# A change to a kernel

A Trainium2 kernel in Tile. Each change is traced through the code before it is run; then its result is given, and at the end why.

## The reference

~~~python
import numpy as np
import jax
import jax.numpy as jnp
def _softmax(x, axis=-1):
    return jax.nn.softmax(x, axis=axis)
def _gelu(x):
    return jax.nn.gelu(x, approximate=True)
def _silu(x):
    return jax.nn.silu(x)
def _sigmoid(x):
    return jax.nn.sigmoid(x)
def _layernorm(x, axis=-1, eps=1e-05):
    m = jnp.mean(x, axis=axis, keepdims=True)
    v = jnp.var(x, axis=axis, keepdims=True)
    return (x - m) / jnp.sqrt(v + eps)
def _scatter_add(tgt, idx, src, axis=0):
    return tgt.at[idx].add(src)
def _segment_sum(src, seg, n):
    return jax.ops.segment_sum(src, seg, n)
kernel_name = 'mk_xattn_ffn_d1_seqx_r4_3297f5'
def setup_inputs(seed: int=0):
    np.random.seed(seed)
    _w = jnp.asarray
    def _rec_inputs():
        import jax
        import jax.numpy as jnp
        _rk = jax.random.key(seed)
        x = 7.22e-05 + 1 * jax.random.normal(jax.random.fold_in(_rk, 1), (32, 256, 256), jnp.float32)
        _lenS = 256 - jax.random.randint(jax.random.fold_in(_rk, 7), (32,), 0, max(1, 256 // 4) + 1, jnp.int32)
        _lenS2 = 77 - jax.random.randint(jax.random.fold_in(_rk, 8), (32,), 0, max(1, 77 // 4) + 1, jnp.int32)
        _ctx_1024P = jax.random.normal(jax.random.fold_in(_rk, 11), (32, 16, 256), jnp.float32)
        _ctx_1024c = jax.random.dirichlet(jax.random.fold_in(_rk, 511), 0.3 * jnp.ones((16,), jnp.float32), (32, 77))
        _ctx_1024t = jnp.einsum('bsk,bkd->bsd', _ctx_1024c, _ctx_1024P)
        _ctx_1024t = _ctx_1024t * jax.lax.rsqrt(jnp.mean(jnp.square(_ctx_1024t)) + 1e-12) * 0.953939
        ctx_1024 = 4.13588e-05 + 0.999923 * (_ctx_1024t + 0.3 * jax.random.normal(jax.random.fold_in(_rk, 611), (32, 77, 256), jnp.float32))
        return (x, ctx_1024)
    x, ctx_1024 = _rec_inputs()
    def _L0_xattn_setup():
        import jax, jax.numpy as jnp
        import numpy as np
        B, T, D, H = (4, 512, 256, 8)
        HD = D // H
        def _heads(t):
            b, t_, _ = t.shape
            return t.reshape(b, t_, H, HD).transpose(0, 2, 1, 3)
        key = jax.random.key(seed)
        ks = jax.random.split(key, 10)
        s = 1.0 / np.sqrt(D)
        return {'x': jax.random.normal(ks[0], (B, T, D), jnp.float32), 'y': jax.random.normal(ks[1], (B, T, D), jnp.float32), 'Wq': jax.random.normal(ks[2], (D, D), jnp.float32) * s, 'bq': jnp.zeros((D,), jnp.float32), 'Wk': jax.random.normal(ks[3], (D, D), jnp.float32) * s, 'bk': jnp.zeros((D,), jnp.float32), 'Wv': jax.random.normal(ks[4], (D, D), jnp.float32) * s, 'bv': jnp.zeros((D,), jnp.float32), 'Wo': jax.random.normal(ks[5], (D, D), jnp.float32) * s, 'bo': jnp.zeros((D,), jnp.float32)}
    _L0_xattn_all = _L0_xattn_setup()
    _L0_xattn_in = {k: v for k, v in _L0_xattn_all.items() if k in ('Wq', 'bq', 'Wk', 'bk', 'Wv', 'bv', 'Wo', 'bo')}
    del _L0_xattn_all
    def _L0_ffn_setup():
        import jax, jax.numpy as jnp
        import numpy as np
        D_IN, D_HID = (256, 1024)
        def _ternary(key, shape):
            return jax.random.randint(key, shape, -1, 2).astype(jnp.float32)
        def _tlin(x, w, s):
            return jnp.einsum('bsi,oi->bso', x, w) * s
        key = jax.random.key(seed)
        ks = jax.random.split(key, 12)
        inv = lambda fan: 1.0 / np.sqrt(fan).astype(np.float32)
        return {'x': jax.random.normal(ks[0], (4, 512, D_IN), dtype=jnp.float32), 'w1_w': _ternary(ks[1], (D_HID, D_IN)), 'w1_s': jax.random.uniform(ks[2], (D_HID,), dtype=jnp.float32) * inv(D_IN), 'w2_w': _ternary(ks[3], (D_HID, D_IN)), 'w2_s': jax.random.uniform(ks[4], (D_HID,), dtype=jnp.float32) * inv(D_IN), 'h1_w': _ternary(ks[5], (D_HID, D_HID)), 'h1_s': jax.random.uniform(ks[6], (D_HID,), dtype=jnp.float32) * inv(D_HID), 'h2_w': _ternary(ks[7], (D_HID, D_HID)), 'h2_s': jax.random.uniform(ks[8], (D_HID,), dtype=jnp.float32) * inv(D_HID), 'w3_w': _ternary(ks[9], (D_IN, D_HID)), 'w3_s': jax.random.uniform(ks[10], (D_IN,), dtype=jnp.float32) * inv(D_HID)}
    _L0_ffn_all = _L0_ffn_setup()
    _L0_ffn_in = {k: v for k, v in _L0_ffn_all.items() if k in ('w1_w', 'w1_s', 'w2_w', 'w2_s', 'h1_w', 'h1_s', 'h2_w', 'h2_s', 'w3_w', 'w3_s')}
    del _L0_ffn_all
    return {'x': x, 'ctx_1024': ctx_1024, 'L0_xattn_Wq': _L0_xattn_in['Wq'], 'L0_xattn_bq': _L0_xattn_in['bq'], 'L0_xattn_Wk': _L0_xattn_in['Wk'], 'L0_xattn_bk': _L0_xattn_in['bk'], 'L0_xattn_Wv': _L0_xattn_in['Wv'], 'L0_xattn_bv': _L0_xattn_in['bv'], 'L0_xattn_Wo': _L0_xattn_in['Wo'], 'L0_xattn_bo': _L0_xattn_in['bo'], 'L0_ffn_w1_w': _L0_ffn_in['w1_w'], 'L0_ffn_w1_s': _L0_ffn_in['w1_s'], 'L0_ffn_w2_w': _L0_ffn_in['w2_w'], 'L0_ffn_w2_s': _L0_ffn_in['w2_s'], 'L0_ffn_h1_w': _L0_ffn_in['h1_w'], 'L0_ffn_h1_s': _L0_ffn_in['h1_s'], 'L0_ffn_h2_w': _L0_ffn_in['h2_w'], 'L0_ffn_h2_s': _L0_ffn_in['h2_s'], 'L0_ffn_w3_w': _L0_ffn_in['w3_w'], 'L0_ffn_w3_s': _L0_ffn_in['w3_s']}
def reference(x, ctx_1024, L0_xattn_Wq, L0_xattn_bq, L0_xattn_Wk, L0_xattn_bk, L0_xattn_Wv, L0_xattn_bv, L0_xattn_Wo, L0_xattn_bo, L0_ffn_w1_w, L0_ffn_w1_s, L0_ffn_w2_w, L0_ffn_w2_s, L0_ffn_h1_w, L0_ffn_h1_s, L0_ffn_h2_w, L0_ffn_h2_s, L0_ffn_w3_w, L0_ffn_w3_s):
    import jax
    import jax.numpy as jnp
    def _L0_xattn_ref(x, y, Wq, bq, Wk, bk, Wv, bv, Wo, bo):
        import jax, jax.numpy as jnp
        import numpy as np
        B, T, D, H = (4, 512, 256, 8)
        HD = D // H
        def _heads(t):
            b, t_, _ = t.shape
            return t.reshape(b, t_, H, HD).transpose(0, 2, 1, 3)
        Tq, Tk = (x.shape[1], y.shape[1])
        q = _heads(x @ Wq.T + bq)
        k = _heads(y @ Wk.T + bk)
        v = _heads(y @ Wv.T + bv)
        scale = 1.0 / np.sqrt(HD)
        logits = jnp.einsum('bhqd,bhkd->bhqk', q, k) * scale
        causal = jnp.triu(jnp.full((Tq, Tk), -jnp.inf, jnp.float32), k=1)
        logits = logits + causal
        attn = jax.nn.softmax(logits, axis=-1)
        ctx = jnp.einsum('bhqk,bhkd->bhqd', attn, v)
        ctx = ctx.transpose(0, 2, 1, 3).reshape(x.shape[0], Tq, D)
        out = ctx @ Wo.T + bo
        return out
    def _L0_ffn_ref(x, w1_w, w1_s, w2_w, w2_s, h1_w, h1_s, h2_w, h2_s, w3_w, w3_s):
        import jax, jax.numpy as jnp
        import numpy as np
        D_IN, D_HID = (256, 1024)
        def _ternary(key, shape):
            return jax.random.randint(key, shape, -1, 2).astype(jnp.float32)
        def _tlin(x, w, s):
            return jnp.einsum('bsi,oi->bso', x, w) * s
        h = jax.nn.silu(_tlin(x, w1_w, w1_s)) * _tlin(x, w2_w, w2_s)
        h = jax.nn.gelu(_tlin(h, h1_w, h1_s), approximate=False)
        h = jax.nn.gelu(_tlin(h, h2_w, h2_s), approximate=False)
        return _tlin(h, w3_w, w3_s)
    x = x + _L0_xattn_ref(_layernorm(x, axis=-1), ctx_1024, L0_xattn_Wq, L0_xattn_bq, L0_xattn_Wk, L0_xattn_bk, L0_xattn_Wv, L0_xattn_bv, L0_xattn_Wo, L0_xattn_bo)
    x = x + _L0_ffn_ref(_layernorm(x, axis=-1), L0_ffn_w1_w, L0_ffn_w1_s, L0_ffn_w2_w, L0_ffn_w2_s, L0_ffn_h1_w, L0_ffn_h1_s, L0_ffn_h2_w, L0_ffn_h2_s, L0_ffn_w3_w, L0_ffn_w3_s)
    return x
_drawn_inputs = setup_inputs
def setup_inputs(seed=0):
    import zlib
    import numpy as np
    out = dict(_drawn_inputs(seed))
    spreads = {'L0_xattn_bq': (0.0, 0.1),
     'L0_xattn_bk': (0.0, 0.1),
     'L0_xattn_bv': (0.0, 0.1),
     'L0_xattn_bo': (0.0, 0.1)}
    factors = {}
    for name, (base, spread) in spreads.items():
        noise = np.random.default_rng([zlib.crc32(name.encode()), seed]).standard_normal(out[name].shape)
        drawn = base * np.exp(spread * noise) if base else spread * noise
        out[name] = jnp.asarray(drawn.astype(out[name].dtype))
    for name, factor in factors.items():
        out[name] = (out[name] * factor).astype(out[name].dtype)
    return out
~~~

## The kernel

This version passes the check below.

~~~python
import numpy as np
from contextlib import ExitStack
import concourse.bass as bass
import concourse.tile as tile
from concourse import mybir
from concourse.masks import make_identity
F32 = mybir.dt.float32
F32R = mybir.dt.float32r
AF = mybir.ActivationFunctionType
ALU = mybir.AluOpType
AX = mybir.AxisListType
PSUM = bass.MemoryType.PSUM
DRAM = bass.MemoryType.DRAM
B, T, D, NKEY, H, HD, DH = 32, 256, 256, 77, 8, 32, 1024
P = 128
KT = B * NKEY
NQ = 7
NG = KT // NQ
HK = H * NKEY
HG = HK // 2
NC = 5
VC = (NG + P - 1) // P
NCHECK = 22
EPS = 1e-5
SCALE = 1.0 / float(np.sqrt(HD))
S1, S2, SH1, SH2, BQ, BK, BV = 0, 8, 16, 24, 32, 34, 36
PAIRS = [(0, 0), (1, 0), (2, 0), (2, 1), (3, 1), (4, 1)]
def value_pieces():
    out = []
    for h in range(H):
        at, end = h * NKEY, (h + 1) * NKEY
        while at < end:
            c = at // P
            n = min(end, (c + 1) * P) - at
            out.append((PAIRS.index((c, h // 4)), at - c * P, n, h, at - h * NKEY))
            at += n
    return out
def f32(ap):
    return ap.bitcast(F32)
def xattn_ffn(tc: tile.TileContext, x, yT, wqT, wkT, wvT, woT, w1T, w2T, h1T, h2T, w3T, vecs, rows, mask, out):
    nc = tc.nc
    whole = ExitStack()
    const = whole.enter_context(tc.tile_pool(name="const", bufs=1))
    dram = whole.enter_context(tc.tile_pool(name="dram", bufs=1, space=DRAM))
    ident = const.tile([P, P], F32, name="ident")
    make_identity(nc, ident)
    vec = const.tile([P, 38], F32, name="vec")
    nc.sync.dma_start(vec, vecs)
    row = const.tile([P, 2, D], F32, name="row")
    nhalf = const.tile([P, 2], F32, name="nhalf")
    nc.gpsimd.memset(nhalf, -0.5)
    ones = const.tile([P, P], F32, name="ones")
    nc.gpsimd.memset(ones, 1.0)
    inexact = const.tile([P, NCHECK], F32, name="inexact")
    nc.gpsimd.memset(inexact, 0.0)
    kd = dram.tile([P, 4, KT], F32, name="kd")
    vd = dram.tile([KT, 2, D], F32, name="vd")
    x1d = dram.tile([B * T, D], F32, name="x1d")
    sources = (("w1", w1T, 2, DH), ("w2", w2T, 2, DH), ("h1", h1T, 8, DH), ("h2", h2T, 8, DH), ("w3", w3T, 8, D))
    def row_stats(pool, src, name):
        st = pool.tile([P, 2, 6], F32, tag="st", name=f"st{name}")
        mv = pool.tile([P, 2, 2], F32, tag="mv", name=f"mv{name}")
        for t in range(2):
            nc.vector.bn_stats(st[:, t], src[:, t])
        for t in range(2):
            nc.vector.bn_aggr(mv[:, t], st[:, t])
        ve = pool.tile([P, 2], F32, tag="ve", name=f"ve{name}")
        nc.vector.tensor_scalar_add(ve, mv[:, :, 1], EPS)
        rs = pool.tile([P, 2], F32, tag="rs", name=f"rs{name}")
        nc.gpsimd.tensor_tensor(rs, ve, nhalf, ALU.pow)
        return mv, rs
    def norm_rows(pool, src, stats, name):
        mv, rs = stats
        xn = pool.tile([P, 2, D], F32, tag="xn", name=f"xn{name}")
        for t in range(2):
            nc.vector.tensor_scalar(xn[:, t], src[:, t], mv[:, t, 0:1], rs[:, t:t + 1], ALU.subtract, ALU.mult)
        return xn
    def fast_path():
        es = ExitStack()
        fast = es.enter_context(tc.tile_pool(name="fast", bufs=1))
        w1p = es.enter_context(tc.tile_pool(name="work1", bufs=1))
        w2p = es.enter_context(tc.tile_pool(name="work2", bufs=2))
        psf = es.enter_context(tc.tile_pool(name="psf", bufs=4, space=PSUM))
        psa = es.enter_context(tc.tile_pool(name="psa", bufs=2, space=PSUM))
        psb = es.enter_context(tc.tile_pool(name="psb", bufs=1, space=PSUM))
        def load_x(b):
            xt = w2p.tile([P, 2, D], F32, tag="x", name=f"x{b}")
            nc.sync.dma_start(xt, x[b * T:(b + 1) * T].rearrange("(t p) d -> p t d", p=P))
            return xt
        S = {b: {} for b in range(B)}
        def load_next_x(b):
            S[b]["x"] = load_x(b)
        msk = fast.tile([P, NKEY], F32, name="msk")
        kb = fast.tile([P, 2, 2, 4, NKEY], F32R, name="kb")
        vb = fast.tile([P, 6, 2, P], F32R, name="vb")
        pbs = [fast.tile([P, NC * P], F32, name=f"pb{i}") for i in range(2)]
        for t in (kb, vb):
            nc.gpsimd.memset(f32(t), 0.0)
        for t in pbs:
            nc.gpsimd.memset(t[:, HK:], 0.0)
        wf = {}
        for name, src, kk, n in sources:
            wf[name] = fast.tile([P, kk, n], F32R, name=name)
        chunks = [(name, src, k, max(1, 1024 // n), n) for name, src, kk, n in sources for k in range(0, kk, max(1, 1024 // n))]
        def load_w(i):
            name, src, k, step, n = chunks[i]
            nc.gpsimd.dma_start(wf[name][:, k:k + step], src[k * P:(k + step) * P].rearrange("(k p) n -> p k n", p=P))
        def load_ws(a, b):
            for i in range(a, b):
                load_w(i)
        def load_kv(b, at=None):
            keys = kd if at is None else krs[at].rearrange("p g s n -> p (g s) n").bitcast(F32)
            for j in range(4):
                r = slice(j * HD, (j + 1) * HD)
                nc.sync.dma_start(f32(kb[r, :, :, j].rearrange("p g s n -> p (g s) n")), keys[r, :, b * NKEY:(b + 1) * NKEY])
        def load_v(b, part=None):
            for (p, r0, n, h, k0) in value_pieces()[slice(None) if part is None else slice(3 * part, 3 * part + 3)]:
                nc.sync.dma_start(f32(vb[r0:r0 + n, p, :, (h % 4) * HD:(h % 4 + 1) * HD]), vd[b * NKEY + k0:b * NKEY + k0 + n, :, h * HD:(h + 1) * HD])
        def transpose_split(xn, name):
            ps = psa.tile([P, 2, T], F32, tag="a", name=f"pt{name}")
            for k in range(2):
                for t in range(2):
                    nc.tensor.transpose(ps[:, k, t * P:(t + 1) * P], xn[:, t, k * P:(k + 1) * P], ident)
            xr = w1p.tile([P, 2, 2, T], F32R, tag=f"xr{name[0]}", name=f"xr{name}")
            nc.scalar.copy(xr[:, 0], ps)
            nc.vector.tensor_sub(xr[:, 1], ps, f32(xr[:, 0]))
            return xr
        def biased_split(ps, col, tag, b):
            r = w1p.tile([P, 2, 2, T], F32R, tag=tag, name=f"{tag}{b}")
            for g in range(2):
                bias = vec[:, col + g:col + g + 1]
                nc.scalar.activation(r[:, 0, g], ps[:, g], AF.Identity, bias=bias)
                nc.vector.scalar_tensor_tensor(r[:, 1, g], ps[:, g], bias, f32(r[:, 0, g]), ALU.add, ALU.subtract)
            return r
        def a_stats(b):
            S[b]["st"] = row_stats(w1p, S[b]["x"], f"a{b}")
        def a_norm(b):
            xt = S[b]["x"]
            S[b]["xn"] = norm_rows(w1p, xt, S[b].pop("st"), f"a{b}")
            nc.gpsimd.tensor_tensor(xt, xt, row[:, 0:1].to_broadcast([P, 2, D]), ALU.add)
        def a_transpose(b):
            S[b]["xr"] = transpose_split(S[b].pop("xn"), f"a{b}")
        def a_query(b):
            xr = S[b].pop("xr")
            pq = psa.tile([P, 2, T], F32, tag="a", name=f"pq{b}")
            for g in range(2):
                n = 0
                for k in range(2):
                    for (a, c) in ((0, 0), (0, 1), (1, 0)):
                        nc.tensor.matmul(pq[:, g], lhsT=ws["wq"][:, a, k, g * P:(g + 1) * P], rhs=xr[:, c, k], start=n == 0, stop=n == 5)
                        n += 1
            S[b]["qr"] = biased_split(pq, BQ, "qr", b)
        def a_logits(b, t):
            qr = S[b]["qr"]
            tt = slice(t * P, (t + 1) * P)
            pl = psb.tile([P, 2, 512], F32, tag="b", name=f"pl{b}_{t}")
            for g in range(2):
                for n, (a, c) in enumerate(((0, 0), (0, 1), (1, 0))):
                    nc.tensor.matmul(pl[:, g, :HG], lhsT=qr[:, a, g, tt], rhs=kb[:, g, c].rearrange("p h n -> p (h n)"),
                                     start=n == 0, stop=n == 2)
            lv = pl[:, :, :HG].rearrange("p g (h n) -> p g h n", n=NKEY)
            s = w2p.tile([P, H, NKEY], F32, tag="s", name=f"s{b}_{t}")
            sv = s.rearrange("p (g h) n -> p g h n", g=2)
            mx = w2p.tile([P, H], F32, tag="mx", name=f"mx{b}_{t}")
            src = lv
            if t == 0:
                for g in range(2):
                    nc.vector.tensor_add(sv[:, g], lv[:, g], msk.unsqueeze(1).to_broadcast([P, 4, NKEY]))
                src = sv
            nc.vector.tensor_reduce(mx.rearrange("p (g h) -> p g h", g=2), src, AX.X, ALU.max)
            for g in range(2):
                nc.vector.tensor_sub(sv[:, g], src[:, g], mx[:, g * 4:(g + 1) * 4].unsqueeze(2).to_broadcast([P, 4, NKEY]))
            S[b][f"s{t}"] = s
        def a_softmax(b, t):
            s = S[b].pop(f"s{t}")
            nc.scalar.activation(s, s, AF.Exp, scale=SCALE)
            sm = w2p.tile([P, H], F32, tag="sm", name=f"sm{b}_{t}")
            nc.vector.tensor_reduce(sm, s, AX.X, ALU.add)
            nc.vector.reciprocal(sm, sm)
            nc.vector.tensor_mul(pbs[t][:, :HK].rearrange("p (h n) -> p h n", n=NKEY), s, sm.unsqueeze(2).to_broadcast([P, H, NKEY]))
        def a_probs(b, t):
            if t == 0:
                S[b]["pr"] = w1p.tile([P, 2, NC, T], F32R, tag="pr", name=f"pr{b}")
            pr = S[b]["pr"]
            tt = slice(t * P, (t + 1) * P)
            pp = psb.tile([P, 8, P], F32, tag="b", name=f"pp{b}_{t}")
            for c in range(NC):
                nc.tensor.transpose(pp[:, c], pbs[t][:, c * P:(c + 1) * P], ident)
            nc.scalar.copy(pr[:, 0, :, tt], pp[:, :NC])
            nc.vector.tensor_sub(pr[:, 1, :, tt], pp[:, :NC], f32(pr[:, 0, :, tt]))
        def a_values(b):
            pr = S[b].pop("pr")
            pc = psa.tile([P, 2, T], F32, tag="a", name=f"pc{b}")
            for g in range(2):
                n = 0
                for p, (c, gg) in enumerate(PAIRS):
                    if gg != g:
                        continue
                    for (a, e) in ((0, 0), (0, 1), (1, 0)):
                        nc.tensor.matmul(pc[:, g], lhsT=vb[:, p, a], rhs=pr[:, e, c], start=n == 0, stop=n == 8)
                        n += 1
            S[b]["cr"] = biased_split(pc, BV, "cr", b)
        def a_output(b):
            cr, xt = S[b].pop("cr"), S[b].pop("x")
            po = psa.tile([P, 2, D], F32, tag="a", name=f"po{b}")
            for t in range(2):
                n = 0
                for g in range(2):
                    for (a, c) in ((0, 0), (0, 1), (1, 0)):
                        nc.tensor.matmul(po[:, t], lhsT=cr[:, a, g, t * P:(t + 1) * P], rhs=ws["wo"][:, c, g], start=n == 0, stop=n == 5)
                        n += 1
            x1 = w2p.tile([P, 2, D], F32, tag="x1", name=f"x1_{b}")
            nc.vector.tensor_add(x1, po, xt)
            nc.sync.dma_start(x1d[b * T:(b + 1) * T].rearrange("(t p) d -> p t d", p=P), x1)
            S[b]["x1"] = x1
            S[b]["st"] = row_stats(w1p, x1, f"f{b}")
        def a_norm2(b):
            S[b]["xn"] = norm_rows(w1p, S[b]["x1"], S[b].pop("st"), f"f{b}")
        def a_transpose2(b):
            S[b]["x2r"] = transpose_split(S[b].pop("xn"), f"f{b}")
        kvs = ExitStack()
        kvw = kvs.enter_context(tc.tile_pool(name="kvw", bufs=1))
        kvy = kvs.enter_context(tc.tile_pool(name="kvy", bufs=2))
        kv = kvs.enter_context(tc.tile_pool(name="kv", bufs=2))
        y012 = w1p.tile([P, 3, 2, NG], F32, tag="pr", name="y012")
        y3 = w1p.tile([P, 2, NG], F32, tag="cr", name="y3")
        y4 = w1p.tile([P, 2, NG], F32, tag="xrf", name="y4")
        y56 = kvw.tile([P, 2, 2, NG], F32, name="y56")
        stage = [y012[:, 0], y012[:, 1], y012[:, 2], y3, y4, y56[:, 0], y56[:, 1]]
        def load_y(q):
            nc.sync.dma_start(stage[q], yT[:, q * NG:(q + 1) * NG].rearrange("(k p) n -> p k n", p=P))
        def split_y(q):
            yr = yrs[q] = kvy.tile([P, 2, 2, NG], F32R, tag="yr", name=f"yr{q}")
            nc.scalar.copy(yr[:, 0], stage[q])
            (nc.vector if q == 0 else nc.gpsimd).tensor_tensor(yr[:, 1], stage[q], f32(yr[:, 0]), ALU.subtract)
        yrs, krs, ws, wss = {}, {}, {}, {}
        load_y(0)
        def load_weight(name):
            src, tag = {"wk": (wkT, "s"), "wv": (wvT, "s"), "wq": (wqT, "x1"), "wo": (woT, "x1")}[name]
            st = wss[name] = w2p.tile([P, 2, D], F32, tag=tag, name=f"st_{name}")
            nc.sync.dma_start(st, src.rearrange("(k p) n -> p k n", p=P))
        def split_weight(name):
            pool, st = fast if name in ("wq", "wo") else kvw, wss.pop(name)
            w = ws[name] = pool.tile([P, 2, 2, D], F32R, name=name)
            nc.scalar.copy(w[:, 0], st)
            nc.vector.tensor_sub(w[:, 1], st, f32(w[:, 0]))
        load_weight("wk")
        load_weight("wv")
        S[0]["x"] = load_x(0)
        load_weight("wq")
        load_y(1)
        nc.sync.dma_start(row, rows.rearrange("p (a d) -> p a d", a=2))
        nc.sync.dma_start(msk, mask)
        S[1]["x"] = load_x(1)
        for q in range(2, NQ):
            load_y(q)
        load_weight("wo")
        split_weight("wk")
        split_y(0)
        split_weight("wv")
        wk, wv = ws["wk"], ws["wv"]
        a_stats(0)
        split_weight("wq")
        def project(q):
            yr = yrs.pop(q)
            if q + 1 < NQ:
                split_y(q + 1)
            if q < 4:
                load_ws(3 * q, 3 * q + 3)
            kr = krs[q] = kv.tile([P, 2, 2, NG], F32R, tag="kr", name=f"kr{q}")
            for g in range(2):
                pk = psf.tile([P, 512], F32, tag="f", name=f"pk{q}_{g}")
                n = 0
                for k in range(2):
                    for (a, b) in ((0, 0), (0, 1), (1, 0)):
                        nc.tensor.matmul(pk[:, :NG], lhsT=wk[:, a, k, g * P:(g + 1) * P], rhs=yr[:, b, k],
                                         start=n == 0, stop=n == 5)
                        n += 1
                bk = vec[:, BK + g:BK + g + 1]
                nc.scalar.activation(kr[:, g, 0], pk[:, :NG], AF.Identity, bias=bk)
                nc.vector.scalar_tensor_tensor(kr[:, g, 1], pk[:, :NG], bk, f32(kr[:, g, 0]), ALU.add, ALU.subtract)
            yield
            nc.sync.dma_start(kd[:, :, q * NG:(q + 1) * NG], f32(kr.rearrange("p g s n -> p (g s) n")))
            vr = kv.tile([P, VC, 2, D], F32R, tag="vr", name=f"vr{q}")
            for i in range(VC):
                n0, n1 = i * P, min((i + 1) * P, NG)
                rows_ = n1 - n0
                pv = psf.tile([P, 512], F32, tag="f", name=f"pv{q}_{i}")
                n = 0
                for k in range(2):
                    for (a, b) in ((0, 0), (0, 1), (1, 0)):
                        nc.tensor.matmul(pv[:rows_, :D], lhsT=yr[:, a, k, n0:n1], rhs=wv[:, b, k], start=n == 0, stop=n == 5)
                        n += 1
                nc.scalar.copy(vr[:rows_, i, 0], pv[:rows_, :D])
                nc.vector.tensor_sub(vr[:rows_, i, 1], pv[:rows_, :D], f32(vr[:rows_, i, 0]))
                if i >= VC - 2:
                    c0, c1 = (0, VC - 1) if i == VC - 2 else (VC - 1, VC)
                    nc.sync.dma_start(vd[q * NG + c0 * P:q * NG + n1].rearrange("(c p) s d -> p c s d", p=min(P, n1 - c0 * P)),
                                      f32(vr[:min(P, n1 - c0 * P), c0:c1]))
            yield
        first = {
            1: [(a_norm, 0), (a_transpose, 0), (load_kv, 0, 0), (a_stats, 1)],
            2: [(a_query, 0)],
            3: [(a_norm, 1), (a_logits, 0, 0), (load_v, 0, 0)],
            4: [(a_logits, 0, 1), (a_transpose, 1)],
            5: [(a_softmax, 0, 0), (a_softmax, 0, 1), (load_v, 0, 1), (load_v, 0, 2)],
            6: [(a_query, 1), (split_weight, None, "wo"), (load_v, 0, 3)],
            7: [(a_probs, 0, 0)],
            8: [(a_probs, 0, 1)],
            9: [(a_values, 0), (load_kv, 1)],
            11: [(a_output, 0), (load_next_x, 2)],
            12: [(a_norm2, 0), (a_logits, 1, 0)],
            13: [(a_transpose2, 0)],
            14: [(a_stats, 2), (load_ws, None, 12, NCHECK)],
        }
        def keys_values():
            for q in range(NQ):
                yield from project(q)
        for _ in run_steps(keys_values(), 0, first, B):
            pass
        kvs.close()
        ffa = es.enter_context(tc.tile_pool(name="ffa", bufs=1))
        ff2 = es.enter_context(tc.tile_pool(name="ff2", bufs=2))
        ffp = es.enter_context(tc.tile_pool(name="ff1", bufs=1))
        def split(h, tag, b, copy=nc.scalar.copy):
            r = (ffa if tag[1] == "A" else ffp).tile([P, 2, 2, T], F32R, tag=tag, name=f"{tag}_{b}")
            copy(r[:, 0], h)
            nc.vector.tensor_sub(r[:, 1], h, f32(r[:, 0]))
            return r
        def group(ps, w, m, acts, ks, nk):
            for k in ks:
                for e in range(2):
                    nc.tensor.matmul(ps, lhsT=w[:, k, m * P:(m + 1) * P], rhs=acts(e, k), start=k == 0 and e == 0, stop=k == nk - 1 and e == 1)
        def hidden(b, name, w, sv, acts):
            outs, ps = [], {}
            def finish(mm):
                h = ff2.tile([P, 2, T], F32, tag="h", name=f"h{name}{b}_{mm}")
                for i in range(2):
                    m = 2 * mm + i
                    nc.scalar.activation(h[:, i], ps[mm][:, i], AF.Gelu, scale=vec[:, sv + m:sv + m + 1])
                outs.append(split(h, f"r{name}{mm}", b))
            for mm in range(2):
                ps[mm] = psf.tile([P, 2, T], F32, tag="f", name=f"p{name}{b}_{mm}")
                group(ps[mm][:, 0], w, 2 * mm, acts, range(6), 8)
            for mm in range(2):
                group(ps[mm][:, 0], w, 2 * mm, acts, range(6, 8), 8)
            yield
            for mm in range(4):
                if mm not in ps:
                    ps[mm] = psf.tile([P, 2, T], F32, tag="f", name=f"p{name}{b}_{mm}")
                    group(ps[mm][:, 0], w, 2 * mm, acts, range(8), 8)
                    yield
                group(ps[mm][:, 1], w, 2 * mm + 1, acts, range(8), 8)
                finish(mm)
                yield
            return outs
        def ffn(b):
            x1, x2r = S[b].pop("x1"), S[b].pop("x2r")
            a1 = []
            for mm in range(4):
                pg = psf.tile([P, 2, T], F32, tag="f", name=f"pg{b}_{mm}")
                pu = psf.tile([P, 2, T], F32, tag="f", name=f"pu{b}_{mm}")
                for i in range(2):
                    group(pg[:, i], wf["w1"], 2 * mm + i, lambda e, k: x2r[:, e, k], range(2), 2)
                for i in range(2):
                    group(pu[:, i], wf["w2"], 2 * mm + i, lambda e, k: x2r[:, e, k], range(2), 2)
                sg = ff2.tile([P, 2, T], F32, tag="sg", name=f"sg{b}_{mm}")
                h = ff2.tile([P, 2, T], F32, tag="h", name=f"h0{b}_{mm}")
                for i in range(2):
                    m = 2 * mm + i
                    nc.scalar.activation(sg[:, i], pg[:, i], AF.Silu, scale=vec[:, S1 + m:S1 + m + 1])
                    nc.vector.scalar_tensor_tensor(h[:, i], pu[:, i], vec[:, S2 + m:S2 + m + 1], sg[:, i], ALU.mult, ALU.mult)
                a1.append(split(h, f"rA{mm}", b, nc.vector.tensor_copy))
                yield
            a2 = yield from hidden(b, "B", wf["h1"], SH1, lambda e, k: a1[k // 2][:, e, k % 2])
            a3 = yield from hidden(b, "A", wf["h2"], SH2, lambda e, k: a2[k // 2][:, e, k % 2])
            ps = [psf.tile([P, D], F32, tag="f", name=f"po3{b}_{t}") for t in range(2)]
            for ks in (range(6), range(6, 8)):
                for t in range(2):
                    for k in ks:
                        for e in range(2):
                            nc.tensor.matmul(ps[t], lhsT=a3[k // 2][:, e, k % 2, t * P:(t + 1) * P], rhs=wf["w3"][:, k],
                                             start=k == 0 and e == 0, stop=k == 7 and e == 1)
            o = ffp.tile([P, 2, D], F32, tag="o", name=f"o{b}")
            for t in range(2):
                nc.vector.tensor_mul(o[:, t], ps[t], row[:, 1])
            nc.gpsimd.tensor_tensor(o, o, x1, ALU.add)
            nc.sync.dma_start(out[b * T:(b + 1) * T].rearrange("(t p) d -> p t d", p=P), o)
            yield
        def load_check(i):
            name, src, k, step, n = chunks[i]
            wt = S["wt"] = ffp.tile([P, step, n], F32, tag="wt", name=f"wt{i}")
            nc.sync.dma_start(wt, src[k * P:(k + step) * P].rearrange("(k p) n -> p k n", p=P))
        def check_weights(i):
            name, src, k, step, n = chunks[i]
            wt = S.pop("wt")
            ne = ffp.tile([P, step, n], mybir.dt.bfloat16, tag="ne", name=f"ne{i}")
            nc.vector.scalar_tensor_tensor(ne, wt, 1.0, f32(wf[name][:, k:k + step]), ALU.mult, ALU.not_equal,
                                           accum_out=inexact[:, i:i + 1])
        hooks = {
            0: [(a_logits, 1, 1), (load_kv, 2)],
            2: [(a_transpose, 2)],
            4: [(a_query, 2), (a_softmax, 1, 0), (a_softmax, 1, 1)],
            8: [(a_probs, 1, 0)],
            10: [(a_probs, 1, 1)],
            11: [(a_values, 1), (load_v, 2)],
            14: [(a_output, 1), (a_norm2, 1), (load_next_x, 3)],
            17: [(a_transpose2, 1), (a_stats, 3)],
            18: [(a_norm, 3), (a_logits, 2, 0)],
        }
        for b in range(B):
            for i, _ in enumerate(run_steps(ffn(b), b, hooks, B)):
                if b == 0 and i == 0:
                    a_norm(2)
                    load_v(1)
                if b < len(chunks) and i in (5, 12):
                    (load_check if i == 5 else check_weights)(b)
        es.close()
    def general_path():
        with tc.tile_pool(name="flag", bufs=1) as fp, tc.tile_pool(name="flagp", bufs=1, space=PSUM) as fps:
            part = fp.tile([P, 1], F32, name="part")
            nc.vector.tensor_reduce(part, inexact, AX.X, ALU.add)
            total = fps.tile([P, 1], F32, name="total")
            nc.tensor.matmul(total[:1], lhsT=part, rhs=ones[:, 0:1], start=True, stop=True)
            count = fp.tile([1, 1], mybir.dt.int32, name="count")
            nc.vector.tensor_copy(count, total[:1])
            found = nc.values_load(count[0:1, 0:1], min_val=0, max_val=2 * DH * (D + DH) + D * DH)
        with tc.If(found > 0):
            es = ExitStack()
            gw = es.enter_context(tc.tile_pool(name="gw", bufs=1))
            ga = es.enter_context(tc.tile_pool(name="ga", bufs=1))
            gs = es.enter_context(tc.tile_pool(name="gs", bufs=2))
            gp = es.enter_context(tc.tile_pool(name="gp", bufs=2, space=PSUM))
            wg = {}
            for name, src, kk, n in sources:
                wg[name] = gw.tile([P, kk, n], F32, name=f"g{name}")
                nc.sync.dma_start(wg[name], src.rearrange("(k p) n -> p k n", p=P))
            with tc.For_i(0, B * T, T) as at:
                x1 = gs.tile([P, 2, D], F32, name="gx1")
                nc.sync.dma_start(x1, x1d[bass.ds(at, T)].rearrange("(t p) d -> p t d", p=P))
                xn = norm_rows(gs, x1, row_stats(gs, x1, "g"), "g")
                ps = gp.tile([P, 2, T], F32, tag="t", name="gt")
                for k in range(2):
                    for t in range(2):
                        nc.tensor.transpose(ps[:, k, t * P:(t + 1) * P], xn[:, t, k * P:(k + 1) * P], ident)
                x2 = ga.tile([P, 2, T], F32, name="gx2")
                nc.vector.tensor_copy(x2, ps)
                def product(w, acts, m, nk, tag):
                    p = gp.tile([P, T], F32, tag=tag, name=f"g{tag}")
                    for k in range(nk):
                        nc.tensor.matmul(p, lhsT=w[:, k, m * P:(m + 1) * P], rhs=acts[:, k], start=k == 0, stop=k == nk - 1)
                    return p
                acts = ga.tile([P, 8, T], F32, name="gh0")
                for m in range(8):
                    pg = product(wg["w1"], x2, m, 2, "g")
                    pu = product(wg["w2"], x2, m, 2, "u")
                    sg = gs.tile([P, T], F32, name="gsg")
                    nc.scalar.activation(sg, pg, AF.Silu, scale=vec[:, S1 + m:S1 + m + 1])
                    nc.vector.scalar_tensor_tensor(acts[:, m], pu, vec[:, S2 + m:S2 + m + 1], sg, ALU.mult, ALU.mult)
                for name, sv in (("h1", SH1), ("h2", SH2)):
                    nxt = ga.tile([P, 8, T], F32, name=f"gh{name}")
                    for m in range(8):
                        p = product(wg[name], acts, m, 8, "g")
                        nc.scalar.activation(nxt[:, m], p, AF.Gelu, scale=vec[:, sv + m:sv + m + 1])
                    acts = nxt
                o = gs.tile([P, 2, D], F32, name="go")
                for t in range(2):
                    p = gp.tile([P, D], F32, tag="u", name="gu")
                    for k in range(8):
                        nc.tensor.matmul(p, lhsT=acts[:, k, t * P:(t + 1) * P], rhs=wg["w3"][:, k], start=k == 0, stop=k == 7)
                    nc.vector.tensor_mul(o[:, t], p, row[:, 1])
                nc.vector.tensor_add(o, o, x1)
                nc.sync.dma_start(out[bass.ds(at, T)].rearrange("(t p) d -> p t d", p=P), o)
            es.close()
    with tc.manual_schedule():
        fast_path()
    general_path()
    whole.close()
def run_steps(units, b, hooks, nb):
    i = 0
    while True:
        for f, d, *args in hooks.get(i, ()):
            if d is None:
                f(*args)
            elif b + d < nb:
                f(b + d, *args)
        try:
            next(units)
        except StopIteration:
            return
        yield
        i += 1
_INS = ["x", "yT", "wqT", "wkT", "wvT", "woT", "w1T", "w2T", "h1T", "h2T", "w3T", "vecs", "rows", "mask"]
def kernel(x, ctx_1024, L0_xattn_Wq, L0_xattn_bq, L0_xattn_Wk, L0_xattn_bk, L0_xattn_Wv, L0_xattn_bv,
           L0_xattn_Wo, L0_xattn_bo, L0_ffn_w1_w, L0_ffn_w1_s, L0_ffn_w2_w, L0_ffn_w2_s, L0_ffn_h1_w,
           L0_ffn_h1_s, L0_ffn_h2_w, L0_ffn_h2_s, L0_ffn_w3_w, L0_ffn_w3_s):
    import concourse.bacc as bacc
    from concourse.bass_utils import run_bass_kernel_spmd
    c = np.ascontiguousarray
    tr = lambda w: c(np.asarray(w).T)
    col = lambda v: np.asarray(v).reshape(-1, P).T
    q, j = np.arange(P)[:, None], np.arange(NKEY)[None, :]
    arrays = {
        "x": c(np.asarray(x).reshape(B * T, D)),
        "yT": tr(np.asarray(ctx_1024).reshape(KT, D)),
        "wqT": tr(L0_xattn_Wq), "wkT": tr(L0_xattn_Wk), "wvT": tr(L0_xattn_Wv), "woT": tr(L0_xattn_Wo),
        "w1T": tr(L0_ffn_w1_w), "w2T": tr(L0_ffn_w2_w), "h1T": tr(L0_ffn_h1_w), "h2T": tr(L0_ffn_h2_w), "w3T": tr(L0_ffn_w3_w),
        "vecs": c(np.concatenate([col(v) for v in (L0_ffn_w1_s, L0_ffn_w2_s, L0_ffn_h1_s, L0_ffn_h2_s,
                                                   L0_xattn_bq, L0_xattn_bk, L0_xattn_bv)], axis=1)),
        "rows": c(np.broadcast_to(np.concatenate([np.asarray(L0_xattn_bo), np.asarray(L0_ffn_w3_s)])[None], (P, 2 * D))),
        "mask": np.where(j <= q, 0.0, -1e38).astype(np.float32),
    }
    nc = bacc.Bacc("TRN2", target_bir_lowering=False, num_devices=1)
    args = [nc.dram_tensor(f"in_{n}", arrays[n].shape, mybir.dt.from_np(arrays[n].dtype), kind="ExternalInput").ap() for n in _INS]
    args.append(nc.dram_tensor("out_0", (B * T, D), F32, kind="ExternalOutput").ap())
    with tile.TileContext(nc) as tc:
        xattn_ffn(tc, *args)
    r = run_bass_kernel_spmd(nc, [{f"in_{n}": arrays[n] for n in _INS}], core_ids=[0])
    return r.results[0]["out_0"].reshape(B, T, D)
~~~

## The check

Each version is built for the chip and then run in the instruction-level simulator with its race detector on. The run must end, and the outputs must be finite and agree with the reference within bounds. A version can fail by a data race, a semaphore race, a deadlock, NaN or inf, wrong values, a read of memory that it has not written, or a refusal by the build. The simulator fills memory that was never written with NaN and refuses most reads of bytes that still belong to an earlier tile. Tile gives a tile its slot at its first write; tiles of one tag take their slots in the order in which the code first writes them, while other ready work may be reordered; a deadlock over slots is found when the kernel is built. The race detector takes semaphore waits and drains, with what follows from them, as order. Queue order serves between TensorE's matmuls and transposes, except in the row-tile case below; on another engine it does not order a compute instruction's write after an earlier compute instruction's read, whatever the distance. It also counts as data races, when nothing orders them, two engines on one PSUM bank and 32-partition quadrant, reads included; two matmuls from different row tiles of one tiling mode into one bank and quadrant; and two Pool instructions in which different Q7 cores both read or both write the same 16 partitions, the cores being counted from each operand's start partition. A wait on an engine's compute instruction covers its earlier compute instructions. Most reads of SBUF or PSUM bytes last written under another tensor's name are refused, padding included.

## Change 1, to the kernel above

~~~diff
--- before.py
+++ after.py
@@ -37,7 +37,7 @@
     return out
 def f32(ap):
     return ap.bitcast(F32)
-def xattn_ffn(tc: tile.TileContext, x, yT, wqT, wkT, wvT, woT, w1T, w2T, h1T, h2T, w3T, vecs, rows, mask, out):
+def xattn_ffn(tc: tile.TileContext, x, xT, yT, wqT, wkT, wvT, woT, w1T, w2T, h1T, h2T, w3T, vecs, rows, mask, out):
     nc = tc.nc
     whole = ExitStack()
     const = whole.enter_context(tc.tile_pool(name="const", bufs=1))
@@ -56,6 +56,7 @@
     kd = dram.tile([P, 4, KT], F32, name="kd")
     vd = dram.tile([KT, 2, D], F32, name="vd")
     x1d = dram.tile([B * T, D], F32, name="x1d")
+    std = dram.tile([B, 2, P, 2], F32, name="std")
     sources = (("w1", w1T, 2, DH), ("w2", w2T, 2, DH), ("h1", h1T, 8, DH), ("h2", h2T, 8, DH), ("w3", w3T, 8, D))
     def row_stats(pool, src, name):
         st = pool.tile([P, 2, 6], F32, tag="st", name=f"st{name}")
@@ -66,14 +67,12 @@
             nc.vector.bn_aggr(mv[:, t], st[:, t])
         ve = pool.tile([P, 2], F32, tag="ve", name=f"ve{name}")
         nc.vector.tensor_scalar_add(ve, mv[:, :, 1], EPS)
-        rs = pool.tile([P, 2], F32, tag="rs", name=f"rs{name}")
-        nc.gpsimd.tensor_tensor(rs, ve, nhalf, ALU.pow)
-        return mv, rs
-    def norm_rows(pool, src, stats, name):
-        mv, rs = stats
+        nc.gpsimd.tensor_tensor(mv[:, :, 1], ve, nhalf, ALU.pow)
+        return mv
+    def norm_rows(pool, src, mv, name):
         xn = pool.tile([P, 2, D], F32, tag="xn", name=f"xn{name}")
         for t in range(2):
-            nc.vector.tensor_scalar(xn[:, t], src[:, t], mv[:, t, 0:1], rs[:, t:t + 1], ALU.subtract, ALU.mult)
+            nc.vector.tensor_scalar(xn[:, t], src[:, t], mv[:, t, 0:1], mv[:, t, 1:2], ALU.subtract, ALU.mult)
         return xn
     def fast_path():
         es = ExitStack()
@@ -91,7 +90,7 @@
         def load_next_x(b):
             S[b]["x"] = load_x(b)
         msk = fast.tile([P, NKEY], F32, name="msk")
-        kb = fast.tile([P, 2, 2, 4, NKEY], F32R, name="kb")
+        kb = fast.tile([P, 2, 2, 2, 2, NKEY], F32R, name="kb")
         vb = fast.tile([P, 6, 2, P], F32R, name="vb")
         pbs = [fast.tile([P, NC * P], F32, name=f"pb{i}") for i in range(2)]
         for t in (kb, vb):
@@ -110,20 +109,18 @@
                 load_w(i)
         def load_kv(b, at=None):
             keys = kd if at is None else krs[at].rearrange("p g s n -> p (g s) n").bitcast(F32)
+            keys = keys[:, :, b * NKEY:(b + 1) * NKEY]
             for j in range(4):
-                r = slice(j * HD, (j + 1) * HD)
-                nc.sync.dma_start(f32(kb[r, :, :, j].rearrange("p g s n -> p (g s) n")), keys[r, :, b * NKEY:(b + 1) * NKEY])
+                r, i = slice(j * HD, (j + 1) * HD), (j ^ 2) * HD
+                nc.sync.dma_start(f32(kb[r, j // 2, :, :, j % 2].rearrange("p g s n -> p (g s) n")), keys[r])
+                nc.sync.dma_start(f32(kb[i:i + HD, j // 2, :, 0, j % 2]), keys[r, 0::2])
         def load_v(b, part=None):
             for (p, r0, n, h, k0) in value_pieces()[slice(None) if part is None else slice(3 * part, 3 * part + 3)]:
                 nc.sync.dma_start(f32(vb[r0:r0 + n, p, :, (h % 4) * HD:(h % 4 + 1) * HD]), vd[b * NKEY + k0:b * NKEY + k0 + n, :, h * HD:(h + 1) * HD])
-        def transpose_split(xn, name):
-            ps = psa.tile([P, 2, T], F32, tag="a", name=f"pt{name}")
-            for k in range(2):
-                for t in range(2):
-                    nc.tensor.transpose(ps[:, k, t * P:(t + 1) * P], xn[:, t, k * P:(k + 1) * P], ident)
-            xr = w1p.tile([P, 2, 2, T], F32R, tag=f"xr{name[0]}", name=f"xr{name}")
-            nc.scalar.copy(xr[:, 0], ps)
-            nc.vector.tensor_sub(xr[:, 1], ps, f32(xr[:, 0]))
+        def split_rows(src, tag, name):
+            xr = w1p.tile([P, 2, 2, T], F32R, tag=tag, name=name)
+            nc.scalar.copy(xr[:, 0], src)
+            nc.vector.tensor_sub(xr[:, 1], src, f32(xr[:, 0]))
             return xr
         def biased_split(ps, col, tag, b):
             r = w1p.tile([P, 2, 2, T], F32R, tag=tag, name=f"{tag}{b}")
@@ -133,13 +130,20 @@
                 nc.vector.scalar_tensor_tensor(r[:, 1, g], ps[:, g], bias, f32(r[:, 0, g]), ALU.add, ALU.subtract)
             return r
         def a_stats(b):
-            S[b]["st"] = row_stats(w1p, S[b]["x"], f"a{b}")
+            st = row_stats(w1p, S[b]["x"], f"a{b}")
+            nc.sync.dma_start(std[b].rearrange("t p w -> p t w"), st)
+            bc = S[b]["bc"] = w1p.tile([P, 2, T], F32, tag="bc", name=f"bc{b}")
+            nc.sync.dma_start(bc.rearrange("p w n -> p (w n)"), std[b].rearrange("t p w -> (t p w)").unsqueeze(0).to_broadcast([P, 2 * T]))
+            xt = S[b]["xt"] = w1p.tile([P, 2, T], F32, tag="xt", name=f"xt{b}")
+            nc.sync.dma_start(xt, xT[:, b * T:(b + 1) * T].rearrange("(k p) n -> p k n", p=P))
         def a_norm(b):
-            xt = S[b]["x"]
-            S[b]["xn"] = norm_rows(w1p, xt, S[b].pop("st"), f"a{b}")
-            nc.gpsimd.tensor_tensor(xt, xt, row[:, 0:1].to_broadcast([P, 2, D]), ALU.add)
-        def a_transpose(b):
-            S[b]["xr"] = transpose_split(S[b].pop("xn"), f"a{b}")
+            xt = S[b]["xt"]
+            bc = S[b].pop("bc").rearrange("p w n -> p (w n)").rearrange("p (n w) -> p w n", w=2)
+            for w, op in enumerate((ALU.subtract, ALU.mult)):
+                nc.vector.tensor_tensor(xt, xt, bc[:, w].unsqueeze(1).to_broadcast([P, 2, T]), op)
+            nc.gpsimd.tensor_tensor(S[b]["x"], S[b]["x"], row[:, 0:1].to_broadcast([P, 2, D]), ALU.add)
+        def a_split(b):
+            S[b]["xr"] = split_rows(S[b].pop("xt"), "xra", f"xra{b}")
         def a_query(b):
             xr = S[b].pop("xr")
             pq = psa.tile([P, 2, T], F32, tag="a", name=f"pq{b}")
@@ -149,28 +153,34 @@
                     for (a, c) in ((0, 0), (0, 1), (1, 0)):
                         nc.tensor.matmul(pq[:, g], lhsT=ws["wq"][:, a, k, g * P:(g + 1) * P], rhs=xr[:, c, k], start=n == 0, stop=n == 5)
                         n += 1
-            S[b]["qr"] = biased_split(pq, BQ, "qr", b)
-        def a_logits(b, t):
+            qr = S[b]["qr"] = w1p.tile([P, 2, 2, T], F32R, tag="qr", name=f"qr{b}")
+            for g in range(2):
+                bias = vec[:, BQ + g:BQ + g + 1]
+                for i in range(2):
+                    r = slice(64 * i, 64 * i + 64)
+                    nc.scalar.activation(qr[r, g, i], pq[r, g], AF.Identity, bias=bias[r])
+                for i in range(2):
+                    r, o = slice(64 * i, 64 * i + 64), slice(64 - 64 * i, 128 - 64 * i)
+                    nc.vector.scalar_tensor_tensor(qr[o, g, i], pq[r, g], bias[r], f32(qr[r, g, i]), ALU.add, ALU.subtract)
+        def a_logits(b, t, g):
             qr = S[b]["qr"]
-            tt = slice(t * P, (t + 1) * P)
-            pl = psb.tile([P, 2, 512], F32, tag="b", name=f"pl{b}_{t}")
-            for g in range(2):
-                for n, (a, c) in enumerate(((0, 0), (0, 1), (1, 0))):
-                    nc.tensor.matmul(pl[:, g, :HG], lhsT=qr[:, a, g, tt], rhs=kb[:, g, c].rearrange("p h n -> p (h n)"),
-                                     start=n == 0, stop=n == 2)
-            lv = pl[:, :, :HG].rearrange("p g (h n) -> p g h n", n=NKEY)
-            s = w2p.tile([P, H, NKEY], F32, tag="s", name=f"s{b}_{t}")
-            sv = s.rearrange("p (g h) n -> p g h n", g=2)
+            if g == 0:
+                S[b][f"s{t}"] = w2p.tile([P, H, NKEY], F32, tag="s", name=f"s{b}_{t}")
+            s = S[b][f"s{t}"]
+            pl = psb.tile([P, 2, 512], F32, tag="b", name=f"pl{b}_{t}{g}")
+            for i in range(2):
+                nc.tensor.matmul(pl[:, i, :HG], lhsT=qr[:, g, i, t * P:(t + 1) * P], rhs=kb[:, i, g].rearrange("p s h n -> p (s h n)"),
+                                 start=True, stop=True)
+            sg = s[:, g * 4:(g + 1) * 4].rearrange("p (i h) n -> p i (h n)", i=2)
+            nc.scalar.copy(sg, pl[:, :, HG // 2:HG])
+            nc.vector.tensor_add(sg, pl[:, :, :HG // 2], sg)
+            if g == 0:
+                return
+            if t == 0:
+                nc.vector.tensor_add(s, s, msk.unsqueeze(1).to_broadcast([P, H, NKEY]))
             mx = w2p.tile([P, H], F32, tag="mx", name=f"mx{b}_{t}")
-            src = lv
-            if t == 0:
-                for g in range(2):
-                    nc.vector.tensor_add(sv[:, g], lv[:, g], msk.unsqueeze(1).to_broadcast([P, 4, NKEY]))
-                src = sv
-            nc.vector.tensor_reduce(mx.rearrange("p (g h) -> p g h", g=2), src, AX.X, ALU.max)
-            for g in range(2):
-                nc.vector.tensor_sub(sv[:, g], src[:, g], mx[:, g * 4:(g + 1) * 4].unsqueeze(2).to_broadcast([P, 4, NKEY]))
-            S[b][f"s{t}"] = s
+            nc.vector.tensor_reduce(mx, s, AX.X, ALU.max)
+            nc.vector.tensor_sub(s, s, mx.unsqueeze(2).to_broadcast([P, H, NKEY]))
         def a_softmax(b, t):
             s = S[b].pop(f"s{t}")
             nc.scalar.activation(s, s, AF.Exp, scale=SCALE)
@@ -217,7 +227,12 @@
         def a_norm2(b):
             S[b]["xn"] = norm_rows(w1p, S[b]["x1"], S[b].pop("st"), f"f{b}")
         def a_transpose2(b):
-            S[b]["x2r"] = transpose_split(S[b].pop("xn"), f"f{b}")
+            xn = S[b].pop("xn")
+            ps = psa.tile([P, 2, T], F32, tag="a", name=f"pt{b}")
+            for k in range(2):
+                for t in range(2):
+                    nc.tensor.transpose(ps[:, k, t * P:(t + 1) * P], xn[:, t, k * P:(k + 1) * P], ident)
+            S[b]["x2r"] = split_rows(ps, "xrf", f"xrf{b}")
         kvs = ExitStack()
         kvw = kvs.enter_context(tc.tile_pool(name="kvw", bufs=1))
         kvy = kvs.enter_context(tc.tile_pool(name="kvy", bufs=2))
@@ -225,8 +240,8 @@
         y012 = w1p.tile([P, 3, 2, NG], F32, tag="pr", name="y012")
         y3 = w1p.tile([P, 2, NG], F32, tag="cr", name="y3")
         y4 = w1p.tile([P, 2, NG], F32, tag="xrf", name="y4")
-        y56 = kvw.tile([P, 2, 2, NG], F32, name="y56")
-        stage = [y012[:, 0], y012[:, 1], y012[:, 2], y3, y4, y56[:, 0], y56[:, 1]]
+        y5 = kvw.tile([P, 2, NG], F32, name="y5")
+        stage = [y012[:, 0], y012[:, 1], y012[:, 2], y3, y4, y5, y3]
         def load_y(q):
             nc.sync.dma_start(stage[q], yT[:, q * NG:(q + 1) * NG].rearrange("(k p) n -> p k n", p=P))
         def split_y(q):
@@ -252,7 +267,7 @@
         nc.sync.dma_start(row, rows.rearrange("p (a d) -> p a d", a=2))
         nc.sync.dma_start(msk, mask)
         S[1]["x"] = load_x(1)
-        for q in range(2, NQ):
+        for q in range(2, NQ - 1):
             load_y(q)
         load_weight("wo")
         split_weight("wk")
@@ -265,6 +280,8 @@
             yr = yrs.pop(q)
             if q + 1 < NQ:
                 split_y(q + 1)
+                if q == 2:
+                    load_y(NQ - 1)
             if q < 4:
                 load_ws(3 * q, 3 * q + 3)
             kr = krs[q] = kv.tile([P, 2, 2, NG], F32R, tag="kr", name=f"kr{q}")
@@ -299,19 +316,20 @@
                                       f32(vr[:min(P, n1 - c0 * P), c0:c1]))
             yield
         first = {
-            1: [(a_norm, 0), (a_transpose, 0), (load_kv, 0, 0), (a_stats, 1)],
-            2: [(a_query, 0)],
-            3: [(a_norm, 1), (a_logits, 0, 0), (load_v, 0, 0)],
-            4: [(a_logits, 0, 1), (a_transpose, 1)],
-            5: [(a_softmax, 0, 0), (a_softmax, 0, 1), (load_v, 0, 1), (load_v, 0, 2)],
-            6: [(a_query, 1), (split_weight, None, "wo"), (load_v, 0, 3)],
-            7: [(a_probs, 0, 0)],
-            8: [(a_probs, 0, 1)],
-            9: [(a_values, 0), (load_kv, 1)],
-            11: [(a_output, 0), (load_next_x, 2)],
-            12: [(a_norm2, 0), (a_logits, 1, 0)],
-            13: [(a_transpose2, 0)],
-            14: [(a_stats, 2), (load_ws, None, 12, NCHECK)],
+            1: [(load_kv, 0, 0), (a_stats, 1)],
+            2: [(a_norm, 0), (a_split, 0)],
+            3: [(a_query, 0), (load_v, 0, 0)],
+            4: [(a_norm, 1), (a_logits, 0, 0, 0)],
+            5: [(a_logits, 0, 0, 1), (load_v, 0, 1), (load_v, 0, 2), (a_split, 1)],
+            6: [(a_logits, 0, 1, 0), (split_weight, None, "wo"), (load_v, 0, 3)],
+            7: [(a_logits, 0, 1, 1), (a_query, 1)],
+            8: [(a_softmax, 0, 0), (a_softmax, 0, 1)],
+            9: [(a_probs, 0, 0), (load_kv, 1)],
+            10: [(a_probs, 0, 1)],
+            11: [(a_values, 0), (load_next_x, 2)],
+            12: [(a_output, 0), (a_logits, 1, 0, 0)],
+            13: [(a_norm2, 0), (a_logits, 1, 0, 1)],
+            14: [(a_transpose2, 0), (a_stats, 2), (load_ws, None, 12, NCHECK)],
         }
         def keys_values():
             for q in range(NQ):
@@ -381,7 +399,7 @@
                         for e in range(2):
                             nc.tensor.matmul(ps[t], lhsT=a3[k // 2][:, e, k % 2, t * P:(t + 1) * P], rhs=wf["w3"][:, k],
                                              start=k == 0 and e == 0, stop=k == 7 and e == 1)
-            o = ffp.tile([P, 2, D], F32, tag="o", name=f"o{b}")
+            o = ff2.tile([P, 2, D], F32, tag="sg", name=f"o{b}")
             for t in range(2):
                 nc.vector.tensor_mul(o[:, t], ps[t], row[:, 1])
             nc.gpsimd.tensor_tensor(o, o, x1, ALU.add)
@@ -398,15 +416,17 @@
             nc.vector.scalar_tensor_tensor(ne, wt, 1.0, f32(wf[name][:, k:k + step]), ALU.mult, ALU.not_equal,
                                            accum_out=inexact[:, i:i + 1])
         hooks = {
-            0: [(a_logits, 1, 1), (load_kv, 2)],
-            2: [(a_transpose, 2)],
+            0: [(a_logits, 1, 1, 0)],
+            1: [(a_logits, 1, 1, 1), (load_kv, 2)],
+            2: [(a_split, 2)],
             4: [(a_query, 2), (a_softmax, 1, 0), (a_softmax, 1, 1)],
             8: [(a_probs, 1, 0)],
             10: [(a_probs, 1, 1)],
             11: [(a_values, 1), (load_v, 2)],
             14: [(a_output, 1), (a_norm2, 1), (load_next_x, 3)],
+            16: [(a_logits, 2, 0, 0)],
             17: [(a_transpose2, 1), (a_stats, 3)],
-            18: [(a_norm, 3), (a_logits, 2, 0)],
+            18: [(a_logits, 2, 0, 1), (a_norm, 3)],
         }
         for b in range(B):
             for i, _ in enumerate(run_steps(ffn(b), b, hooks, B)):
@@ -490,7 +510,7 @@
             return
         yield
         i += 1
-_INS = ["x", "yT", "wqT", "wkT", "wvT", "woT", "w1T", "w2T", "h1T", "h2T", "w3T", "vecs", "rows", "mask"]
+_INS = ["x", "xT", "yT", "wqT", "wkT", "wvT", "woT", "w1T", "w2T", "h1T", "h2T", "w3T", "vecs", "rows", "mask"]
 def kernel(x, ctx_1024, L0_xattn_Wq, L0_xattn_bq, L0_xattn_Wk, L0_xattn_bk, L0_xattn_Wv, L0_xattn_bv,
            L0_xattn_Wo, L0_xattn_bo, L0_ffn_w1_w, L0_ffn_w1_s, L0_ffn_w2_w, L0_ffn_w2_s, L0_ffn_h1_w,
            L0_ffn_h1_s, L0_ffn_h2_w, L0_ffn_h2_s, L0_ffn_w3_w, L0_ffn_w3_s):
@@ -502,6 +522,7 @@
     q, j = np.arange(P)[:, None], np.arange(NKEY)[None, :]
     arrays = {
         "x": c(np.asarray(x).reshape(B * T, D)),
+        "xT": tr(np.asarray(x).reshape(B * T, D)),
         "yT": tr(np.asarray(ctx_1024).reshape(KT, D)),
         "wqT": tr(L0_xattn_Wq), "wkT": tr(L0_xattn_Wk), "wvT": tr(L0_xattn_Wv), "woT": tr(L0_xattn_Wo),
         "w1T": tr(L0_ffn_w1_w), "w2T": tr(L0_ffn_w2_w), "h1T": tr(L0_ffn_h1_w), "h2T": tr(L0_ffn_h2_w), "w3T": tr(L0_ffn_w3_w),
~~~

### Trace

1. The diff, in order.
- Signature: input `xT` is added, and DRAM tile `std` [32,2,128,2].
- `row_stats`: tile `rs` goes. Pool writes the power into `mv[:, :, 1]`, and `norm_rows` reads it there.
- `kb` becomes [P,i,g,s,h,77]. `load_kv` makes eight DMAs instead of four.
- `transpose_split` becomes `split_rows`, with the transposes kept only in `a_transpose2`.
- `a_stats` stores `mv` to `std`, broadcasts it to `bc`, and loads `xt` (both `w1p`, one slot each). `a_norm` normalises `xt`; `a_split` splits it.
- `a_query` writes `qr` by 64-partition halves. `a_logits` takes one group `g` per call, with two matmuls instead of six over both groups.
- `y56` shrinks to `y5`; y6 reuses `y3`. The tables `first` and `hooks` move. `o` takes tag "sg" in `ff2`. The host adds `xT`.

2. Statistics. DVE reads `mv[:, :, 1]` into `ve`, then Pool overwrites that column from `ve`. Both are accesses of one tile, so RAW and WAR are tracked. The operands are SBUF fp32. `general_path` passes the returned `mv` straight to `norm_rows`, so both callers match the new signature.

3. Broadcast layout. `std[b]` flattens as (t p w): 512 values, with token n=t*128+p at 2n+w. `bc` is viewed as "p (n w) -> p w n", so w=0 is the mean and w=1 the inverse deviation. `xt` is [d, k, n], and `bc[:, w].unsqueeze(1)` repeats over k. Subtract then multiply is the layernorm already transposed. The store and the broadcast load of `std` are both on SP, where order is not completion, but `std` is a Tile tile, so its RAW is waited on.

4. Key layout by hand. For j=0, rows 0:32 get `kb[.,0,g,s,0]` high and low, and rows 64:96 get `kb[64:96,0,:,0,0]` high. For j=1, rows 32:64 and 96:128 do the same at h=1. For j=2, rows 64:96 at i=1 and copy rows 0:32. For j=3, rows 96:128 and 32:64. `keys[r, 0::2]` picks s=0 of both g: [32,2,77] on both sides. Are the cells no DMA writes defined? `nc.gpsimd.memset(f32(t), 0.0)` covers all of `kb`, and later loads overwrite the same cells only.

5. Query layout. i=0 writes high q to rows 0:64 and low q to rows 64:128; i=1 writes high to 64:128 and low to 0:64. The two halves fill all of `qr[:, g, i]`. Column block s=0 gives qhi·Khi + qlo·Khi; s=1 gives qhi·Klo. Their sum is the old three products.
Is the shifted DVE output legal? Inputs `pq[r]`, `bias[r]` and `qr[r]` all start at the same partition, so the SBUF inputs share a quadrant. The Trainium skill's VectorE page makes differing SBUF input quadrants the hang and refusal condition; an output in another quadrant than the last output into that memory only makes the instruction held. There is one PSUM tensor input.

6. Logits. `pl[:, i, :308]` lies inside one bank per i, and start=True,stop=True serves because each is a single matmul in its own bank. `sg` is [P,2,154], heads 4g+2i+h, matching j=2i+h. ACT copies s=1 from `pl`, then DVE adds s=0 with `sg`; the DVE add depends on the copy, so the two engines do not meet in the bank. The mask is added after g=1 over all eight heads, and max and subtraction follow. Tile `s` is complete before that: g=0 and g=1 write heads 0-3 and 4-7.

7. Reloads against reads. `load_kv(1)` at 9 follows the logits of batch 0 (4 to 7). Logits (1,0) run at 12 and 13, (1,1) at hooks 0 and 1, then `load_kv(2)` at 1. Logits (2,0) run at 16 and 18. `qr1` is written at 7, after the last logits of batch 0; `qr2` at 4, after batch 1's. `s` tiles 0_0 and 0_1 end in softmax at 8, before `s1_0` at 12. All in order.

8. Staging. `load_y(6)` into `y3` sits after `split_y(3)` in `project(2)`. `split_y(6)` is in `project(5)`, first half at i=10; `cr0` first appears in `a_values(0)` at 11, so the "cr" slot is free. `y5` is split in `project(4)`. `y4` is split in `project(3)`, long before `xrf0` at 14.

9. Slots of `bc` and `xt`. `a_stats(0)` runs before the loop, `a_stats(1)` at 1, but `a_norm(0)` and `a_split(0)` only at 2. Both tags have one slot, so bc1's and xt1's DMAs are written in the code ahead of the last reads of bc0 and xt0. Is that a cycle? The bc1 DMA waits on SP. Behind it on SP stand the xt1 load and the kd and vd stores of q=0. Ahead of `a_norm(0)` on DVE stand the statistics of x1 and the `vr` subtractions; ahead of `a_split(0)` on ACT, the `vr` copies. These need PE results and the loads issued earlier, none of the blocked SP work. The second kr and vr slots are also free. So DVE and ACT finish with bc0 and xt0, and SP continues. No cycle exists in per-engine order; only a strictly serial slot allocator would see one. How `manual_schedule` allocates is not shown.

10. The same shape recurs: `load_next_x(2)` at 11 precedes `a_output(0)` at 12, which last reads x0, with two "x" slots. SP waits; behind it are the q=5 stores. `a_output(0)` needs `cr0`, `wo` and x0, and its earlier neighbours need nothing of those stores. It drains likewise. In the steady state `load_next_x` follows `a_output` at 14, and `a_stats(b+3)` at 17 follows the split of b+2 at 2.

11. Space in bytes per partition. const 3320; fast 308+4928+6144+5120+90112+8192=114804; w1p 48+16+8+2048+4096·4+10240+2048+2048=32840; w2p 2·6624=13248. Common: 164212. Key phase: 8192+2816+11264+23552=45824, total 210036. FFN phase: ffa 16384, ff2 8192, ffp 16384+4096+2048=22528, total 211316. Padding of small tiles adds about 108. Usable is about 208 KiB = 212992, so it fits by about 1.5 KiB. PSUM: 4+2+2=8 banks.

12. Tag "sg" for `o`: 2048 bytes, same shape. The sg tiles of a batch end before `o`, and the next batch's follow it in code order.

13. Weighing. Values, layouts, zeros, banks and space all hold. The riskiest new accesses are the one-slot `bc` and `xt` writes of batch 1 ahead of batch 0's reads; they close because nothing on DVE or ACT up to `a_norm(0)` and `a_split(0)` needs the SP work behind them. A refusal of this as a slot deadlock at build is the main remaining chance; the forecast is a pass.

Verdict before the run: it passes the check (chance of passing: 63 in 100).

### Result

The version passed the check.

## Why change 1 passed

A near version gave wrong values:

~~~text
output 0 (32, 256, 256): relative error 1.037e-01 (under 2e-2 is asked for); farthest at (15, 240, 134): -0.17327897250652313 for -1.843541145324707
~~~

From that version to this one:

~~~diff
--- before.py
+++ after.py
@@ -417,6 +417,6 @@
                                            accum_out=inexact[:, i:i + 1])
         hooks = {
-            0: [(a_logits, 1, 1, 0), (load_kv, 2)],
-            1: [(a_logits, 1, 1, 1)],
+            0: [(a_logits, 1, 1, 0)],
+            1: [(a_logits, 1, 1, 1), (load_kv, 2)],
             2: [(a_split, 2)],
             4: [(a_query, 2), (a_softmax, 1, 0), (a_softmax, 1, 1)],
~~~

`kb` is a single tile, reloaded for each batch, and each `a_logits` call now reads only one group: `rhs=kb[:, i, g]`. The place most easily broken is therefore `load_kv(2)`, which must follow both group calls for `t=1`. The table keeps this with `1: [(a_logits, 1, 1, 1), (load_kv, 2)]`.

The near version had `load_kv` for batch b+2 at hook 0, after `(a_logits, 1, 1, 0)` but before `(a_logits, 1, 1, 1)`. Tile's dependencies follow the order in which the code writes the accesses, so the second call correctly waited for the wrong batch's keys. No race arose, only finite wrong values. Queries 128 to 255, heads 4 to 7, of each batch from 1 to 30 met the next batch's keys. The reported worst point, `(15, 240, 134)`, lies in that half: query 240 belongs to `t=1`. The message names no instruction; the tie rests on the diff and this index.

In the kernel before the change, one `a_logits(b, t)` call covered both groups, so `0: [(a_logits, 1, 1), (load_kv, 2)]` was safe. Batch 0 is safe as well: its last logits are at 7 and `load_kv(1)` is at 9. The rule comes from the code and from Tile's tracking of accesses.

On a chip. No chip run of this version is shown, and a pass in the simulator leaves that open.

The trace in hindsight. Step 7 decided it: it placed "(1,1) at hooks 0 and 1, then `load_kv(2)` at 1", exactly the order the near version broke. The trace ranked step 9 as riskier, though the near fault lay in step 7's lines. The byte totals recount to 210036 and 211316 against about 208 KiB, and PSUM to 8 banks. The pass settles, for the build and the simulator, the early one-slot writes of `bc` and `xt` in step 9 and the early write of x2 in step 10, the shifted DVE output in step 5, and the space sum. Step 9 left `manual_schedule`'s slot handling open as not shown; step 11's padding of about 108 bytes was an estimate.

To carry over. When a call that reads a reused single-slot tile is split into several calls placed in a hook table, check that the reload of that tile comes after the last of the new calls; Tile's dependencies preserve a wrong code order as faithfully as a right one.
